# A change to a kernel

A Trainium2 kernel in Tile for eight cores. Each change is traced through the code before it is run; then its result is given, and at the end why.

## The inputs

From the reference program:

~~~python
kernel_name = 'mk_flamingo_gated_d1_seqx_r8_3b777a'
~~~

The reference program's inputs, by name, type and shape, before any split over the cores:

~~~text
x: bfloat16 [4, 256, 128]
ctx_2048: bfloat16 [4, 256, 256]
mask_BxS2_fk1: bfloat16 [4, 256]
g_xattn: bfloat16 [1]
g_ffn: bfloat16 [1]
L0_xattn_W_src: bfloat16 [256, 256]
L0_xattn_b_src: bfloat16 [256]
L0_xattn_W_tgt: bfloat16 [128, 128]
L0_xattn_b_tgt: bfloat16 [128]
L0_xattn_W_out: bfloat16 [128, 256]
L0_xattn_b_out: bfloat16 [128]
L0_ffn_router_w: bfloat16 [128, 8]
L0_ffn_router_b: bfloat16 [8]
L0_ffn_w1: bfloat16 [8, 128, 1024]
L0_ffn_b1: bfloat16 [8, 1024]
L0_ffn_w2: bfloat16 [8, 512, 128]
L0_ffn_b2: bfloat16 [8, 128]
~~~

## The kernel

This version passes the check below.

~~~python
from concourse import bass, mybir
BF = mybir.dt.bfloat16
F32 = mybir.dt.float32
I32 = mybir.dt.int32
I16 = mybir.dt.int16
U32 = mybir.dt.uint32
ALU = mybir.AluOpType
ACT = mybir.ActivationFunctionType
AX = mybir.AxisListType
def input_shard_spec():
    b = ("core_a", "core_b")
    return {
        "x": (b, "hbm", None),
        "ctx_2048": (b, None, None),
        "mask_BxS2_fk1": (b, None),
    }
def kernel(tc, ins, outs):
    nc = tc.nc
    out = outs[0]
    x, ctx, mask = ins["x"], ins["ctx_2048"], ins["mask_BxS2_fk1"]
    g_x, g_f = ins["g_xattn"], ins["g_ffn"]
    W_src, b_src = ins["L0_xattn_W_src"], ins["L0_xattn_b_src"]
    W_tgt, b_tgt = ins["L0_xattn_W_tgt"], ins["L0_xattn_b_tgt"]
    W_out, b_out = ins["L0_xattn_W_out"], ins["L0_xattn_b_out"]
    r_w, r_b = ins["L0_ffn_router_w"], ins["L0_ffn_router_b"]
    w1, b1 = ins["L0_ffn_w1"], ins["L0_ffn_b1"]
    w2, b2 = ins["L0_ffn_w2"], ins["L0_ffn_b2"]
    P = 128
    CAP, CAP_BITS = 48, 0x4240
    V, S, G, T = nc.vector, nc.scalar, nc.gpsimd, nc.tensor
    with tc.sbuf_pool(name="sb", bufs=1) as sb, tc.psum_pool(name="ps", bufs=1) as psp, tc.psum_pool(name="psw", bufs=1) as pswp, tc.manual_schedule():
        def bank(k, dt=F32):
            n = 512 if dt == F32 else 1024
            return psp.tile([P, n], dt, name=f"bank{k}", tag=f"bank{k}")
        def st(shape, dt, name):
            return sb.tile(shape, dt, name=name)
        def mm(out, lhsT, rhs, start, stop):
            T.matmul(out, lhsT=lhsT, rhs=rhs, start=start, stop=stop, skip_group_check=True)
        x_sb = st([P, P], BF, "x_sb")
        ctx_sb = st([P, 2, 256], BF, "ctx_sb")
        wsrc_sb = st([P, 2, 256], BF, "wsrc_sb")
        wtgt_sb = st([P, P], BF, "wtgt_sb")
        wout_sb = st([P, 256], BF, "wout_sb")
        mbc = st([P, 256], BF, "mbc")
        tmbc = st([P, P], BF, "tmbc")
        gg = st([P, 2], BF, "gg")
        bsrc = st([P, 256], BF, "bsrc")
        bq = st([P, 1], BF, "bq")
        bqf = st([P, 1], F32, "bqf")
        bout = st([P, P], BF, "bout")
        rb = st([P, 8], BF, "rb")
        rw = st([P, 8], BF, "rw")
        b1_sb = st([P, 1024], BF, "b1_sb")
        b2_sb = st([P, P], BF, "b2_sb")
        w1_sb = st([P, 8, 1024], BF, "w1_sb")
        w2_sb = st([P, 4, 8, P], BF, "w2_sb")
        ones = st([P, 512], BF, "ones")
        mones = st([P, P], BF, "mones")
        rones = st([P, P], BF, "rones")
        c32 = st([P, 256], BF, "c32")
        ident = st([P, P], BF, "ident")
        ident2 = st([P, P, 2], BF, "ident2")
        sel = st([P, 3, 8, CAP], BF, "sel")
        blk = st([P, 8, 64], BF, "blk")
        tri = st([P, P], BF, "tri")
        pow2 = st([P, 8], BF, "pow2")
        thr = st([P, 8], BF, "thr")
        D = st([P, 8, 64], BF, "D")
        aT = st([P, 4, 8, 64], BF, "aT")
        pm = st([P, 2], F32, "pm")
        pmi = st([P, 2], I32, "pmi")
        iota8 = st([P, 8], F32, "iota8")
        epst = st([P, 1], F32, "epst")
        mone1 = st([P, 2], F32, "mone1")
        vaug = st([P, 2, 8, 17], BF, "vaug")
        nc.scalar.preload_act_table_set("natural_log_exp_and_others")
        V.memset(ones[:], 1.0)
        V.memset(bsrc[:], 0.0)
        V.memset(bout[:], 0.0)
        V.memset(b2_sb[:], 0.0)
        V.memset(b1_sb[:].bitcast(F32), 0.0)
        nc.sync.dma_start(out=x_sb[:], in_=x[0, :, :])
        nc.scalar.dma_start(out=ctx_sb[:], in_=ctx[0, :, :].rearrange("(c p) f -> p c f", p=P))
        nc.scalar.dma_start(out=wsrc_sb[:], in_=W_src[:, :].rearrange("(c p) f -> p c f", p=P))
        nc.scalar.dma_start(out=wtgt_sb[:], in_=W_tgt[:, :])
        pid = nc.sync.partition_id()
        nc.sync.dma_start(out=tmbc[:], in_=mask[0, bass.ds((pid % 2) * P, P)].partition_broadcast(P))
        nc.sync.dma_start(out=gg[:, 0:1], in_=g_x[:].partition_broadcast(P))
        nc.sync.dma_start(out=gg[:, 1:2], in_=g_f[:].partition_broadcast(P))
        nc.sync.dma_start(out=wout_sb[:], in_=W_out[:, :])
        def w1_load(e):
            nc.sync.dma_start(out=w1_sb[:, e : e + 2, :], in_=w1[e : e + 2, :, :].rearrange("e d f -> d e f"))
        w1_load(0)
        nc.sync.dma_start(out=rw[:], in_=r_w[:, :])
        w1_load(2)
        nc.sync.dma_start(out=bout[0:1, :], in_=b_out[:].unsqueeze(0))
        nc.sync.dma_start(out=rb[:], in_=r_b[:].partition_broadcast(P))
        G.memset(ident[:], 1.0)
        G.affine_select(out=ident[:], in_=ident[:], pattern=[[-1, P]], compare_op=ALU.is_equal, fill=0.0, base=0, channel_multiplier=1)
        G.tensor_copy(ident2[:], ident[:].unsqueeze(2).to_broadcast([P, P, 2]))
        G.iota(pmi[:], pattern=[[0, 2]], base=0, channel_multiplier=1)
        G.dma_start(out=mbc[:], in_=mask[0, :].partition_broadcast(P))
        G.dma_start(out=bsrc[0:1, :], in_=b_src[:].unsqueeze(0))
        G.dma_start(out=bq[:], in_=b_tgt[:].unsqueeze(1))
        G.tensor_copy(bqf[:], bq[:])
        nc.sync.dma_start(out=b1_sb[0:8, :], in_=b1[:, :])
        nc.sync.dma_start(out=b2_sb[0:8, :], in_=b2[:, :])
        w1_load(4)
        w1_load(6)
        for c in range(4):
            nc.sync.dma_start(out=w2_sb[:, c, :, :], in_=w2[:, c * P : (c + 1) * P, :].rearrange("e p d -> p e d"))
        V.memset(epst[:], 1e-5)
        V.memset(mone1[:], -1.0)
        V.memset(mones[:], -1.0)
        V.memset(rones[:], 1.0 / P)
        V.memset(c32[:], 1.0 / 32.0)
        V.memset(vaug[:, :, :, 16:17], 1.0)
        cident = st([P, P], BF, "cident")
        V.tensor_scalar(out=cident[:], in0=ident[:], scalar1=-1.0 / P, scalar2=None, op0=ALU.add)
        warm = pswp.tile([P, 512], F32, name="warm")
        def fill(k, n=256, t=None):
            t = warm if t is None else t
            for _ in range(k):
                mm(t[:, 0:n], ones[:, 0:P], ones[:, 0:n], True, True)
        def rstd_of(mv, nm):
            ln = st([P, 1], F32, nm + "_ln")
            rs = st([P, 1], F32, nm + "_rs")
            S.activation(ln[:], mv[:, 1:2], ACT.Ln, bias=epst[:])
            S.activation(rs[:], ln[:], ACT.Exp, scale=-0.5)
            return rs
        ctxT = st([P, 2, 256], BF, "ctxT")
        wkT = st([P, 2, P], BF, "wkT")
        wvT = st([P, 2, P], BF, "wvT")
        wqT = st([P, P], BF, "wqT")
        woT = st([P, 2, P], BF, "woT")
        xnT = st([P, P], BF, "xnT")
        mb = st([P, 256], BF, "mb")
        tmx = st([P, 2, P], BF, "tmx")
        kT = st([P, 256], BF, "kT")
        qx = st([P, 2, P], BF, "qx")
        xn = st([P, P], BF, "xn")
        bs1 = st([P, 6], F32, "bs1")
        mv1 = st([P, 2], F32, "mv1")
        fill(5, 512)
        V.bn_stats(bs1[:], x_sb[:])
        V.bn_aggr(mv1[:], bs1[:])
        V.tensor_scalar(out=pmi[:], in0=pmi[:], scalar1=16, scalar2=None, op0=ALU.bitwise_and)
        V.tensor_scalar(out=pm[:, 1:2], in0=pmi[:, 1:2], scalar1=1.0 / 64.0, scalar2=None, op0=ALU.mult)
        V.tensor_scalar(out=pm[:, 0:1], in0=pm[:, 1:2], scalar1=-1.0, scalar2=0.25, op0=ALU.mult, op1=ALU.add)
        rs1 = rstd_of(mv1, "ln1")
        V.tensor_scalar(out=xn[:], in0=x_sb[:], scalar1=mv1[:, 0:1], scalar2=rs1[:], op0=ALU.subtract, op1=ALU.mult)
        def flip(k, dst_engine, dst, blocks):
            pt = bank(k, BF)
            n = len(blocks) * P
            for i, blk in enumerate(blocks):
                T.transpose(pt[:, i * P : (i + 1) * P], blk, ident[:])
            return lambda: dst_engine(dst, pt[:, 0:n])
        def masked(dst, src):
            V.tensor_tensor(out=dst, in0=src, in1=mbc[:], op=ALU.mult)
        e0 = flip(0, masked, ctxT[:, 0, :], [ctx_sb[:, c, 0:P] for c in range(2)])
        e1 = flip(1, masked, ctxT[:, 1, :], [ctx_sb[:, c, P : 2 * P] for c in range(2)])
        e2a = flip(2, S.copy, wkT[:, 0, :], [wsrc_sb[:, 0, 0:P]])
        e2b = flip(3, S.copy, wkT[:, 1, :], [wsrc_sb[:, 0, P : 2 * P]])
        e4 = flip(4, V.tensor_copy, wqT[:], [wtgt_sb[:]])
        e3 = flip(5, S.copy, xnT[:], [xn[:]])
        e0()
        e1()
        e2a()
        e2b()
        e4()
        e3()
        V.tensor_scalar(out=mb[:], in0=mbc[:], scalar1=0.0, scalar2=-1e30, op0=ALU.is_equal, op1=ALU.mult)
        for i in range(2):
            V.tensor_scalar(out=tmx[:, i, :], in0=tmbc[:], scalar1=pm[:, i : i + 1], scalar2=None, op0=ALU.mult)
        pk = bank(6)[:, 0:256]
        pq = bank(0)[:, 0:P]
        mm(pk, bsrc[:, 0:P], mbc[:], True, False)
        mm(pk, wkT[:, 0, :], ctxT[:, 0, :], False, False)
        mm(pq, wqT[:], xnT[:], True, True)
        mm(pk, wkT[:, 1, :], ctxT[:, 1, :], False, True)
        wo_raw = st([P, 256], BF, "wo_raw")
        pw = bank(5, BF)
        for fc in range(2):
            T.transpose(pw[:, fc * P : (fc + 1) * P], wsrc_sb[:, 1, fc * P : (fc + 1) * P], ident[:])
        for fc in range(2):
            T.transpose(pw[:, 256 + fc * P : 256 + (fc + 1) * P], wout_sb[:, fc * P : (fc + 1) * P], ident[:])
        mx = st([P, 6], F32, "mx")
        mx3 = st([P, 2], BF, "mx3")
        R3 = st([P, P, 2], BF, "R3")
        R = st([P, 3, 2, P], BF, "R")
        at = st([P, 4, 2, 2, P], BF, "at")
        qd = [slice(32 * j, 32 * j + 32) for j in range(4)]
        v1s = [None] * 4
        v2s = [None] * 4
        for j in range(4):
            v1s[j] = bank(1 + j)[:].rearrange("p (i s) -> p i s", i=2)
            mm(v1s[j], c32[qd[j], 0:P], mb[qd[j], :].unsqueeze(1).to_broadcast([32, 2, 256]), True, False)
        S.copy(kT[:], pk)
        eg = st([P, 2], F32, "eg")
        tg = st([P, 2], F32, "tg")
        tgh = st([P, 1], F32, "tgh")
        G.tensor_scalar(out=eg[:], in0=gg[:], scalar1=40.0, scalar2=2.0, op0=ALU.min, op1=ALU.mult)
        S.activation(eg[:], eg[:], ACT.Exp)
        for i in range(2):
            V.scalar_tensor_tensor(out=qx[:, i, :], in0=pq, scalar=bqf[:], in1=tmx[:, i, :], op0=ALU.add, op1=ALU.mult)
        xc = st([P, P], BF, "xc")
        G.tensor_scalar(out=xc[:], in0=x_sb[:], scalar1=mv1[:, 0:1], scalar2=None, op0=ALU.subtract)
        G.tensor_scalar(out=eg[:], in0=eg[:], scalar1=1.0, scalar2=None, op0=ALU.add)
        G.tensor_tensor(out=tg[:], in0=eg[:], in1=mone1[:], op=ALU.pow)
        S.copy(wvT[:].rearrange("p a b -> p (a b)"), pw[:, 0:256])
        S.copy(wo_raw[:], pw[:, 256:512])
        for i in range(2):
            for j in range(4):
                mm(v1s[j][:, i, :], qx[qd[j], i, :], kT[qd[j], :], False, True)
        rwc = st([P, 8], F32, "rwc")
        def scoreT(js):
            for j in js:
                v2s[j] = (warm if j == 3 else bank((6, 0, 5)[j]))[:].rearrange("p (c n) -> p c n", c=2)
            for c in range(2):
                for j in js:
                    mm(v2s[j][:, c, :], mb[qd[j], c * P : (c + 1) * P], c32[qd[j], :], c == 0, False)
            for c in range(2):
                for j in js:
                    mm(v2s[j][:, c, :], kT[qd[j], c * P : (c + 1) * P], qx[qd[j], :, :].rearrange("p i t -> p (i t)"), False, False)
        def rowmax(j):
            V.tensor_reduce(out=mx[:, 2 * j : 2 * j + 2] if j < 3 else mx3[:], in_=v1s[j], axis=AX.X, op=ALU.max)
            if j < 3:
                S.activation(R[:, j, 0, :], ident[:], ACT.Copy, scale=mx[:, 2 * j : 2 * j + 1])
                G.tensor_tensor(out=R[:, j, 1, :], in0=ident[:], in1=mx[:, 2 * j + 1 : 2 * j + 2].to_broadcast([P, P]), op=ALU.mult)
            else:
                V.tensor_tensor(out=R3[:], in0=ident2[:], in1=mx3[:].unsqueeze(1).to_broadcast([P, P, 2]), op=ALU.mult)
        rowmax(0)
        G.tensor_scalar(out=tg[:], in0=tg[:], scalar1=-2.0, scalar2=1.0, op0=ALU.mult, op1=ALU.add)
        rowmax(1)
        scoreT(range(4))
        def sub_exp(j):
            diag = R[:, j, :, :] if j < 3 else R3[:].rearrange("p t i -> p i t")
            for c in range(2):
                mm(v2s[j][:, c, :].rearrange("p (i t) -> p i t", i=2), mones[:], diag, False, True)
            S.activation(at[:, j, :, :, :].rearrange("p c i t -> p c (i t)"), v2s[j], ACT.Exp)
        pv = bank(1)
        for c in range(2):
            mm(pv[:, c * P : (c + 1) * P], mbc[:, c * P : (c + 1) * P], bsrc[:, P:256], c == 0, False)
        for c in range(2):
            for fc in range(2):
                mm(pv[:, c * P : (c + 1) * P], ctxT[:, fc, c * P : (c + 1) * P], wvT[:, fc, :], False, fc == 1)
        for fc in range(2):
            mm(pv[:, 256 + fc * P : 256 + (fc + 1) * P], wout_sb[:, fc * P : (fc + 1) * P], cident[:], False, True)
        sub_exp(0)
        rowmax(2)
        rowmax(3)
        px2 = bank(3)
        mm(px2[:, P : P + 8], cident[:], rw[:], True, True)
        V.tensor_copy(rwc[:], px2[:, P : P + 8])
        V.tensor_copy(vaug[:, :, :, 0:16], pv[:, 0:256].rearrange("p (c h d) -> p c h d", c=2, d=16))
        V.tensor_scalar(out=woT[:].rearrange("p a b -> p (a b)"), in0=wo_raw[:], scalar1=tg[:, 0:1], scalar2=None, op0=ALU.mult)
        boutg = st([P, P], BF, "boutg")
        boutgc = st([P, P], BF, "boutgc")
        bsum = st([P, 1], F32, "bsum")
        V.scalar_tensor_tensor(out=boutg[:], in0=bout[:], scalar=tg[:, 0:1], in1=ones[:, 0:P], op0=ALU.mult, op1=ALU.mult, accum_out=bsum[:])
        seen = st([P, 8], F32, "seen")
        G.memset(tri[:], 1.0)
        G.affine_select(out=tri[:], in_=tri[:], pattern=[[1, P]], compare_op=ALU.is_gt, fill=0.0, base=0, channel_multiplier=-1)
        G.iota(iota8[:], pattern=[[1, 8]], base=0, channel_multiplier=0, allow_small_or_imprecise_dtypes=True)
        G.iota(pow2[:].bitcast(I16), pattern=[[128, 8]], base=127 * 128, channel_multiplier=0)
        G.iota(thr[:].bitcast(I16), pattern=[[128, 8]], base=CAP_BITS, channel_multiplier=0)
        V.tensor_tensor(out=seen[:], in0=iota8[:], in1=thr[:], op=ALU.add)
        rwh = st([P, 2, 8], BF, "rwh")
        G.tensor_copy(rwh[:, 0, :], rwc[:])
        G.tensor_tensor(out=rwh[:, 1, :], in0=rwc[:], in1=rwh[:, 0, :], op=ALU.subtract)
        woTc = st([P, 2, P], BF, "woTc")
        V.tensor_scalar(out=woTc[:].rearrange("p a b -> p (a b)"), in0=pv[:, 256:512], scalar1=tg[:, 0:1], scalar2=None, op0=ALU.mult)
        G.memset(blk[:], 1.0)
        G.affine_select(out=blk[:], in_=blk[:], pattern=[[-1, 8], [0, 64]], compare_op=ALU.is_equal, fill=0.0, base=0, channel_multiplier=1)
        Mg = st([P, 8], F32, "Mg")
        M = st([P, 2, 8], BF, "M")
        def attnv(j):
            for i in range(2):
                for c in range(2):
                    mm(av[:, 2 * j + i, :], at[:, j, c, i, :], vaug[:, c, 2 * j + i, :], j == 0 and i == 0 and c == 0, c == 1)
        sub_exp(1)
        sub_exp(2)
        sub_exp(3)
        px2c = bank(4)
        mm(px2c[:, 0:P], ident[:], xc[:], True, False)
        mm(px2[:, 0:P], ident[:], x_sb[:], True, False)
        pav = bank(2)
        av = pav[:, 0:136].rearrange("p (h d) -> p h d", d=17)
        attnv(0)
        attnv(1)
        pl = bank(0)
        o = 2 * P + 4 * CAP
        lo_, po_, co_, mo_ = (slice(o + 8 * i, o + 8 * i + 8) for i in range(4))
        px2T = bank(5)
        mm(px2T[:, 0:P], x_sb[:], ident[:], True, False)
        mm(px2T[:, 0:P], boutg[:], ones[:, 0:P], False, False)
        mm(px2T[:, 0:P], woT[:, 0, :], xnT[:], False, True)
        for i in range(2):
            mm(pl[:, mo_], wout_sb[:, P : 2 * P], rwh[:, i, :], i == 0, i == 1)
        mm(px2[:, 0:P], ones[:, 0:P], boutg[:], False, False)
        mm(px2[:, 0:P], xnT[:], woT[:, 0, :], False, False)
        nc.scalar.preload_act_table_set("sqrt_and_others")
        attnv(2)
        attnv(3)
        x2T = st([P, P], F32, "x2T")
        V.tensor_scalar(out=Mg[:], in0=pl[:, mo_], scalar1=tg[:, 0:1], scalar2=None, op0=ALU.mult)
        G.tensor_copy(M[:, 0, :], Mg[:])
        G.tensor_tensor(out=M[:, 1, :], in0=Mg[:], in1=M[:, 0, :], op=ALU.subtract)
        G.iota(sel[:, 0, :, :].bitcast(I16), pattern=[[128, 8], [1, CAP]], base=134 * 128, channel_multiplier=0)
        G.tensor_scalar(out=tgh[:], in0=tg[:, 1:2], scalar1=0.5, scalar2=None, op0=ALU.mult)
        G.tensor_scalar(out=b2_sb[:], in0=b2_sb[:], scalar1=2.0, scalar2=None, op0=ALU.mult)
        G.memset(D[:, :, CAP:64], 0.0)
        identp = st([P, P], BF, "identp")
        G.memset(aT[:, :, :, CAP:64], 0.0)
        mm(px2c[:, 0:P], xnT[:], woTc[:, 0, :], False, False)
        fill(3)
        upd = st([P, 8, 16], BF, "upd")
        rc = st([P, 8], F32, "rc")
        V.reciprocal(rc[:].unsqueeze(2), av[:, :, 16:17])
        V.tensor_tensor(out=upd[:], in0=av[:, :, 0:16], in1=rc[:].unsqueeze(2).to_broadcast([P, 8, 16]), op=ALU.mult)
        updT = st([P, P], BF, "updT")
        flipped = flip(6, V.tensor_copy, updT[:], [upd[:].rearrange("p h d -> p (h d)")])
        V.scalar_tensor_tensor(out=boutgc[:], in0=bsum[:].to_broadcast([P, P]), scalar=-1.0 / P, in1=boutg[:], op0=ALU.mult, op1=ALU.add)
        V.tensor_copy(x2T[:], px2T[:, 0:P])
        flipped()
        fill(1)
        mm(px2c[:, 0:P], ones[:, 0:P], boutgc[:], False, False)
        mm(px2c[:, 0:P], updT[:], woTc[:, 1, :], False, True)
        mm(px2[:, 0:P], updT[:], woT[:, 1, :], False, True)
        for i in range(2):
            mm(pl[:, lo_], updT[:], M[:, i, :], i == 0, False)
        mm(pl[:, lo_], x2T[:], rwc[:], False, True)
        sq = st([P, P], BF, "sq")
        va = st([P, 1], F32, "va")
        sd2 = st([P, 1], F32, "sd2")
        rs2 = st([P, 1], F32, "rs2")
        S.activation(sq[:], px2c[:, 0:P], ACT.Square, scale=P**-0.5, accum_out=va[:])
        S.activation(sd2[:], va[:], ACT.Sqrt, bias=epst[:])
        x2 = st([P, P], F32, "x2")
        S.copy(x2[:], px2[:, 0:P])
        h = [bank(1), bank(5), bank(2), bank(6), bank(4), bank(3)]
        def seed(t, c, two):
            f0 = two * 512 + c * P
            mm(t[:, 0 : 8 * CAP].rearrange("p (e s) -> p e s", s=CAP), b1_sb[:, f0 : f0 + P], blk[:, :, 0:CAP], True, False)
        def yseed(y, first):
            for k in range(4):
                mm(y[k // 2][:, (k % 2) * P : (k % 2 + 1) * P], blk[:, 2 * k : 2 * k + 2, :].rearrange("p e s -> p (e s)"), b2_sb[:], k in first, False)
        y = [pl, warm]
        for q in range(2):
            for two in range(2):
                f0 = two * 512
                mm(
                    h[q][:, two * 4 * CAP : (two + 1) * 4 * CAP].rearrange("p (e s) -> p e s", s=CAP),
                    b1_sb[:, f0 : f0 + P], blk[:, 4 * q : 4 * q + 4, 0:CAP], two == 0, False,
                )
        for k in range(2, 4):
            seed(h[k], k // 2, k % 2)
        x2n = st([P, P], BF, "x2n")
        lg = st([P, 8], F32, "lg")
        V.scalar_tensor_tensor(out=lg[:], in0=rb[:], scalar=sd2[:], in1=pl[:, lo_], op0=ALU.mult, op1=ALU.add)
        V.reciprocal(rs2[:], sd2[:])
        S.activation(x2n[:], px2c[:, 0:P], ACT.Copy, scale=rs2[:])
        nc.scalar.preload_act_table_set("exp_and_others")
        x2hi = st([P, P], BF, "x2hi")
        x2lo = st([P, P], BF, "x2lo")
        G.tensor_copy(x2hi[:], x2[:])
        G.tensor_copy(identp[:].rearrange("p (g i k) -> p i g k", g=2, k=4), ident[:].rearrange("p (i g k) -> p i g k", g=2, k=4))
        G.tensor_tensor(out=x2lo[:], in0=x2[:], in1=x2hi[:], op=ALU.subtract)
        G.iota(sel[:, 1, :, :].bitcast(I16), pattern=[[128, 8], [1, CAP]], base=134 * 128 + CAP, channel_multiplier=0)
        G.memset(sel[:, 2, :, :], 0.0)
        G.iota(sel[:, 2, :, 0 : min(CAP, P - 2 * CAP)].bitcast(I16), pattern=[[128, 8], [1, min(CAP, P - 2 * CAP)]], base=134 * 128 + 2 * CAP, channel_multiplier=0)
        mm(pl[:, po_], ones[:, 0:P], pow2[:], False, False)
        yseed(y, (2,))
        m8 = st([P, 8], F32, "m8")
        i8 = st([P, 8], U32, "i8")
        V.max(m8[:], lg[:])
        V.max_index(i8[:], m8[:], lg[:])
        ohw = st([P, 8], BF, "ohw")
        V.scalar_tensor_tensor(out=ohw[:], in0=iota8[:], scalar=i8[:, 0:1], in1=pow2[:], op0=ALU.is_equal, op1=ALU.mult)
        mm(pl[:, po_], tri[:], ohw[:], False, True)
        mm(pl[:, co_], ones[:, 0:P], ohw[:], False, True)
        fill(2, 256, h[5])
        seed(h[4], 2, 0)
        seed(h[5], 2, 1)
        key8 = st([P, 8], F32, "key8")
        key = st([P, 1], F32, "key")
        V.scalar_tensor_tensor(out=key8[:], in0=iota8[:], scalar=i8[:, 0:1], in1=pl[:, po_], op0=ALU.is_equal, op1=ALU.mult, accum_out=key[:])
        xs = st([P, 8, CAP], BF, "xs")
        th = [st([P, 8 * CAP], BF, f"th{c}") for c in range(4)]
        DT = st([P, 4, P], BF, "DT")
        yb = st([P, 4, P], BF, "yb")
        cnt8 = st([1, 8], F32, "cnt8")
        over = st([1, 2], F32, "over")
        def place(p, q):
            V.tensor_scalar(out=D[:, 4 * q : 4 * q + 4, 0:CAP], in0=sel[:, p, 4 * q : 4 * q + 4, :], scalar1=key[:], scalar2=None, op0=ALU.is_equal)
        def pick(t, q, first=False):
            mm(t.rearrange("p (e s) -> p e s", s=CAP), x2n[:], D[:, 4 * q : 4 * q + 4, 0:CAP], first, True)
        def xs_of(eng, t, q):
            eng(xs[:, 4 * q : 4 * q + 4, :].rearrange("p e s -> p (e s)"), t)
        def dtr(ts, first=False):
            for k in range(4):
                mm(ts[k][:, 8 * CAP : 8 * CAP + P], D[:, 2 * k : 2 * k + 2, :].rearrange("p e s -> p (e s)"), ident[:], first, True)
        def by_piece(ap):
            return ap.rearrange("p (g i k) -> p i g k", g=2, k=4)
        def in_order(ap):
            return ap.rearrange("p (i g k) -> p i g k", g=2, k=4)
        def dt_of(ts, DT, ks=range(4)):
            for k in ks:
                S.activation(by_piece(DT[:, k, :]), in_order(ts[k][:, 8 * CAP : 8 * CAP + P]), ACT.Copy, scale=tgh[:])
        def up_half(c, t, two, es=range(8)):
            f0 = two * 512 + c * P
            for e in es:
                mm(t[:, e * CAP : (e + 1) * CAP], w1_sb[:, e, f0 : f0 + P], xs[:, e, :], False, e == 7)
        def up(c, hg, ha):
            up_half(c, hg, 1)
            up_half(c, ha, 0)
        def tanh(c, hg, es):
            cols = slice(es[0] * CAP, (es[-1] + 1) * CAP)
            S.activation(th[c][:, cols], hg[:, cols], ACT.Tanh, scale=0.5)
        def gate(c, ha, es):
            cols = slice(es[0] * CAP, (es[-1] + 1) * CAP)
            V.scalar_tensor_tensor(
                out=aT[:, c, es[0] : es[-1] + 1, 0:CAP], in0=th[c][:, cols].rearrange("p (e s) -> p e s", s=CAP), scalar=1.0,
                in1=ha[:, cols].rearrange("p (e s) -> p e s", s=CAP), op0=ALU.add, op1=ALU.mult,
            )
        def glu(c, hg, ha):
            tanh(c, hg, range(8))
            gate(c, ha, range(8))
        def down(c, y, es=(0, 5, 2, 7, 4, 1, 6, 3)):
            for e in es:
                k, r = e // 2, 64 * (e % 2)
                mm(y[k // 2][r : r + 64, (k % 2) * P : (k % 2 + 1) * P], aT[:, c, e, :], w2_sb[:, c, e, :], False, c == 3)
        def y_of(eng, y, q, yb):
            eng(yb[:, 2 * q : 2 * q + 2, :].rearrange("p k d -> p (k d)"), y[q][:, 0 : 2 * P])
        px = [t[:, 2 * P : 2 * P + 4 * CAP] for t in y]
        lo, hi = range(4), range(4, 8)
        V.scalar_tensor_tensor(out=cnt8[:], in0=pl[0:1, co_], scalar=1.0, in1=thr[0:1, :], op0=ALU.mult, op1=ALU.is_gt, accum_out=over[:, 0:1])
        for q in range(2):
            place(0, q)
        ET = mybir.EngineType
        full = nc.values_load(over[0:1, 0:1].bitcast(I32), engines=[ET.PE, ET.DVE, ET.Activation])
        for q in range(2):
            pick(px[q], q)
        dts = h[2:6]
        dtr(dts)
        xs_of(S.copy, px[0], 0)
        xs_of(V.tensor_copy, px[1], 1)
        dt_of(dts, DT, (2,))
        V.scalar_tensor_tensor(out=cnt8[:], in0=pl[0:1, co_], scalar=0.5, in1=thr[0:1, :], op0=ALU.mult, op1=ALU.is_gt, accum_out=over[:, 1:2])
        for q in range(2):
            for two in (1, 0):
                for e in range(4 * q, 4 * q + 4):
                    o = two * 4 * CAP + (e % 4) * CAP
                    mm(h[q][:, o : o + CAP], w1_sb[:, e, two * 512 : two * 512 + P], xs[:, e, :], False, e % 4 == 3)
            half = slice(q * 4 * CAP, (q + 1) * 4 * CAP)
            S.activation(th[0][:, half], h[q][:, 4 * CAP : 8 * CAP], ACT.Tanh, scale=0.5)
            V.scalar_tensor_tensor(
                out=aT[:, 0, 4 * q : 4 * q + 4, 0:CAP], in0=th[0][:, half].rearrange("p (e s) -> p e s", s=CAP), scalar=1.0,
                in1=h[q][:, 0 : 4 * CAP].rearrange("p (e s) -> p e s", s=CAP), op0=ALU.add, op1=ALU.mult,
            )
        up(1, h[3], h[2])
        glu(1, h[3], h[2])
        up(2, h[5], h[4])
        tanh(2, h[5], range(8))
        a2 = st([P, 4 * CAP], BF, "a2")
        S.copy(a2[:], h[4][:, 4 * CAP : 8 * CAP])
        t2 = th[2][:, 4 * CAP : 8 * CAP]
        V.tensor_scalar(out=t2, in0=t2, scalar1=1.0, scalar2=None, op0=ALU.add)
        gate(2, h[4], lo)
        G.tensor_tensor(out=aT[:, 2, 4:8, 0:CAP], in0=t2.rearrange("p (e s) -> p e s", s=CAP), in1=a2[:].rearrange("p (e s) -> p e s", s=CAP), op=ALU.mult)
        seed(h[0], 3, 1)
        up_half(3, h[0], 1)
        tanh(3, h[0], lo)
        tanh(3, h[0], hi)
        seed(h[1], 3, 0)
        up_half(3, h[1], 0)
        gate(3, h[1], lo)
        gate(3, h[1], hi)
        dt_of(dts, DT, (0, 1, 3))
        down(0, y)
        down(1, y)
        down(2, y, (0, 1, 2, 3))
        down(3, y, (0, 1, 2, 3))
        down(2, y, (4, 5, 6, 7))
        down(3, y, (4, 5, 6, 7))
        pz = h[0]
        mm(pz[:, 0:P], identp[:], x2hi[:], True, False)
        mm(pz[:, 0:P], identp[:], x2lo[:], False, False)
        y_of(S.copy, y, 0, yb)
        y_of(V.tensor_copy, y, 1, yb)
        for k in range(4):
            mm(pz[:, 0:P], DT[:, k, :], yb[:, k, :], False, k == 3)
        DT2 = st([P, 4, P], BF, "DT2")
        yb2 = st([P, 4, P], BF, "yb2")
        more = st([P, P], F32, "more")
        def again(p):
            for q in range(2):
                place(p, q)
                pick(h[4 + q][:, 0 : 4 * CAP], q, True)
                xs_of(V.tensor_copy, h[4 + q][:, 0 : 4 * CAP], q)
            dtr((h[4], h[5], h[1], h[2]), True)
            dt_of((h[4], h[5], h[1], h[2]), DT2)
            yseed(y, (0, 2))
            for c in range(4):
                seed(h[2], c, 1)
                seed(h[1], c, 0)
                up(c, h[2], h[1])
                glu(c, h[2], h[1])
                down(c, y)
            y_of(S.copy, y, 0, yb2)
            y_of(V.tensor_copy, y, 1, yb2)
            for k in range(4):
                mm(h[3][:, 0:P], DT2[:, k, :], yb2[:, k, :], k == 0, k == 3)
            S.copy(more[:], h[3][:, 0:P])
            V.tensor_tensor(out=pz[:, 0:P], in0=pz[:, 0:P], in1=more[:], op=ALU.add)
        with tc.If(full != 0, preferred_fallthrough_block=False):
            again(1)
            fuller = nc.values_load(over[0:1, 1:2].bitcast(I32), engines=[ET.PE, ET.DVE, ET.Activation])
            with tc.If(fuller != 0, preferred_fallthrough_block=False):
                again(2)
        fin = st([P, P], BF, "fin")
        S.copy(fin[:], pz[:, 0:P])
        every = [st([P, 4, P], BF, f"every{g}") for g in range(2)]
        with tc.collective(replica_groups=[list(range(8))], shared_outs=[e[:] for e in every], sems=2) as cc:
            for g in range(2):
                cc.remote_dma_broadcast_einops(
                    every[g][:], fin[64 * g : 64 * g + 64, :], remote_sem=cc.sems[g], repeat="R (i k) d -> S (R i) k d", sizes={"k": 4}
                )
            for g in range(2):
                cc.wait_inc(cc.sems[g], 16, acquire=[every[g][:]])
        rows = out[:, :, :].rearrange("b s d -> (b s) d").rearrange("(p g k) d -> g p (k d)", g=2, k=4)
        for g in range(2):
            nc.sync.dma_start(out=rows[g], in_=every[g][:].rearrange("p k d -> p (k d)"))
~~~

## The check

Each version is built for the chip and then run in the instruction-level simulator with its race detector on. The run must end, and the outputs must be finite and agree with the reference within bounds. A version can fail by a data race, a semaphore race, a deadlock, NaN or inf, wrong values, a read of memory that it has not written, or a refusal by the build. The simulator fills memory that was never written with NaN and refuses most reads of bytes that still belong to an earlier tile. Tile gives a tile its slot at its first write; tiles of one tag take their slots in the order in which the code first writes them, while other ready work may be reordered; a deadlock over slots is found when the kernel is built. The race detector takes semaphore waits and drains, with what follows from them, as order. Queue order serves between TensorE's matmuls and transposes, except in the row-tile case below; on another engine it does not order a compute instruction's write after an earlier compute instruction's read, whatever the distance. It also counts as data races, when nothing orders them, two engines on one PSUM bank and 32-partition quadrant, reads included; two matmuls from different row tiles of one tiling mode into one bank and quadrant; and two Pool instructions in which different Q7 cores both read or both write the same 16 partitions, the cores being counted from each operand's start partition. A wait on an engine's compute instruction covers its earlier compute instructions. Most reads of SBUF or PSUM bytes last written under another tensor's name are refused, padding included.

## Change 1, to the kernel above

~~~diff
--- before.py
+++ after.py
@@ -184,10 +184,13 @@
             T.transpose(pw[:, fc * P : (fc + 1) * P], wsrc_sb[:, 1, fc * P : (fc + 1) * P], ident[:])
         for fc in range(2):
             T.transpose(pw[:, 256 + fc * P : 256 + (fc + 1) * P], wout_sb[:, fc * P : (fc + 1) * P], ident[:])
-        mx = st([P, 6], F32, "mx")
-        mx3 = st([P, 2], BF, "mx3")
-        R3 = st([P, P, 2], BF, "R3")
-        R = st([P, 3, 2, P], BF, "R")
+        mx = st([P, 2, 2], F32, "mx")
+        mxb = st([P, 2, 2], BF, "mxb")
+        Rb = st([P, 2, P, 2], BF, "Rb")
+        R = st([P, 2, 2, P], BF, "R")
+        sc3 = st([P, 2, 256], BF, "sc3")
+        sc3b = st([P, 2, 128], BF, "sc3b")
+        sc3c = st([P, 2, 64], BF, "sc3c")
         at = st([P, 4, 2, 2, P], BF, "at")
         qd = [slice(32 * j, 32 * j + 32) for j in range(4)]
         v1s = [None] * 4
@@ -223,18 +226,20 @@
                 for j in js:
                     mm(v2s[j][:, c, :], kT[qd[j], c * P : (c + 1) * P], qx[qd[j], :, :].rearrange("p i t -> p (i t)"), False, False)
         def rowmax(j):
-            V.tensor_reduce(out=mx[:, 2 * j : 2 * j + 2] if j < 3 else mx3[:], in_=v1s[j], axis=AX.X, op=ALU.max)
-            if j < 3:
-                S.activation(R[:, j, 0, :], ident[:], ACT.Copy, scale=mx[:, 2 * j : 2 * j + 1])
-                G.tensor_tensor(out=R[:, j, 1, :], in0=ident[:], in1=mx[:, 2 * j + 1 : 2 * j + 2].to_broadcast([P, P]), op=ALU.mult)
-            else:
-                V.tensor_tensor(out=R3[:], in0=ident2[:], in1=mx3[:].unsqueeze(1).to_broadcast([P, P, 2]), op=ALU.mult)
+            V.tensor_reduce(out=mx[:, j, :] if j < 2 else mxb[:, 0, :], in_=v1s[j], axis=AX.X, op=ALU.max)
+            for i in range(2 if j < 2 else 0):
+                S.activation(R[:, j, i, :], ident[:], ACT.Copy, scale=mx[:, j, i : i + 1])
+        def diagb(j):
+            V.tensor_tensor(out=Rb[:, j - 2, :, :], in0=ident2[:], in1=mxb[:, j - 2, :].unsqueeze(1).to_broadcast([P, P, 2]), op=ALU.mult)
+        S.copy(sc3[:], v1s[3])
+        G.tensor_tensor(out=sc3b[:], in0=sc3[:, :, 0:128], in1=sc3[:, :, 128:256], op=ALU.max)
+        G.tensor_tensor(out=sc3c[:], in0=sc3b[:, :, 0:64], in1=sc3b[:, :, 64:128], op=ALU.max)
         rowmax(0)
         G.tensor_scalar(out=tg[:], in0=tg[:], scalar1=-2.0, scalar2=1.0, op0=ALU.mult, op1=ALU.add)
         rowmax(1)
         scoreT(range(4))
         def sub_exp(j):
-            diag = R[:, j, :, :] if j < 3 else R3[:].rearrange("p t i -> p i t")
+            diag = R[:, j, :, :] if j < 2 else Rb[:, j - 2, :, :].rearrange("p t i -> p i t")
             for c in range(2):
                 mm(v2s[j][:, c, :].rearrange("p (i t) -> p i t", i=2), mones[:], diag, False, True)
             S.activation(at[:, j, :, :, :].rearrange("p c i t -> p c (i t)"), v2s[j], ACT.Exp)
@@ -248,7 +253,9 @@
             mm(pv[:, 256 + fc * P : 256 + (fc + 1) * P], wout_sb[:, fc * P : (fc + 1) * P], cident[:], False, True)
         sub_exp(0)
         rowmax(2)
-        rowmax(3)
+        V.tensor_reduce(out=mxb[:, 1, :], in_=sc3c[:], axis=AX.X, op=ALU.max)
+        diagb(2)
+        diagb(3)
         px2 = bank(3)
         mm(px2[:, P : P + 8], cident[:], rw[:], True, True)
         V.tensor_copy(rwc[:], px2[:, P : P + 8])
~~~

### Trace

1. Hunks in order.
 - Hunk 1: `mx` becomes [P,2,2] F32. `mx3`, `R3` and the three-slot `R` go. `mxb` [P,2,2] BF, `Rb` [P,2,P,2] BF, `R` [P,2,2,P] BF, `sc3` [P,2,256], `sc3b` [P,2,128] and `sc3c` [P,2,64] (all BF) arrive.
 - Hunk 2: `rowmax` handles j=0,1 with F32 maxima and two ScalarE scalings, and j=2 with a bf16 maximum only. `diagb` is new. Bank 4 (`v1s[3]`) is copied by ScalarE to `sc3`, then folded twice on Pool. `sub_exp` picks from `R` or `Rb`.
 - Hunk 3: `rowmax(3)` becomes a VectorE reduce of `sc3c`, followed by `diagb(2)` and `diagb(3)`.

2. Shapes and indices. For j=0, `mx[:, 0, :]` is [P,2], matching the reduce of [P,2,256] along X. The scales `mx[:, 0, 0:1]` and `mx[:, 0, 1:2]` are [P,1]. For j=1 the second row is used, so index 1 of 2 is the top. For j=2, `mxb[:, 0, :]` receives the maxima and `range(0)` emits no scaling. For j=3, `mxb[:, 1, :]` comes from a reduce of [P,2,64]. `Rb[:, j - 2]` is slot 0 or 1, [P,P,2], equal in shape to `ident2` and to the broadcast of `mxb`. Its view `p t i -> p i t` gives [P,2,P], which is what the matmul output `p (i t) -> p i t` asks for. No index runs past its tile.

3. Each new tile's first read after its writer:
 - `sc3`: written whole by `S.copy(sc3[:], v1s[3])`, 2×256 elements, read by the first Pool max over columns 0:128 and 128:256.
 - `sc3b`: written whole (2×128), read as 0:64 and 64:128.
 - `sc3c`: written whole (2×64), read by the late reduce.
 - `mxb`: slot 0 by `rowmax(2)`, slot 1 by the late reduce, both ahead of `diagb(2)` and `diagb(3)`.
 - `R`: four slices by ScalarE, (0,0), (0,1), (1,0), (1,1); read by `sub_exp(0)` and `sub_exp(1)`.
 - `Rb`: both slots by VectorE before `sub_exp(2)` and `sub_exp(3)`, which stand far below hunk 3.
 No other line names `mx3`, `R3` or a third slot of `R`, so nothing stale remains.

4. Are the values the same? Formerly j=3 took the F32 maximum of 256 scores and rounded it to bf16 in `mx3`. Now every score is rounded to bf16 first and the maximum follows. Rounding is monotone, so the maximum of the rounded scores is the rounded maximum. The folds cover 0:128 against 128:256, then 0:64 against 64:128, then 64 columns: all 256 keys for each of two i. For j=2 the F32 maximum was scaled into bf16 `R` by a one or a zero; now it is rounded to bf16 first, with the same entry on the diagonal. A masked score of about -1e30 is finite in bf16, so 0 times it is zero rather than NaN. The subtracted maxima do not change.

5. Does bank 4 meet two engines at once? Writers of `v1s[3]` are the `c32` matmul and the two score matmuls for j=3, all issued before the new copy. The copy therefore waits on TensorE through its tracked read. While it reads bank 4, VectorE reads bank 1 for `rowmax(0)`, a different bank. The next user of the tag is `px2c = bank(4)`, first written by `mm(px2c[:, 0:P], ident[:], xc[:], True, False)` after `sub_exp(3)`. That new tile must wait for the release of the old one, whose accessors now include the ScalarE copy in place of the VectorE reduce. Besides, `sub_exp(3)` needs `Rb`, which needs `sc3c`, which needs the copy, so the dataflow gives the same order.

6. Banks 1, 2 and 3. `rowmax(0)` still reads bank 1 before `pv = bank(1)`. `rowmax(1)` reads bank 2 before `pav`. `rowmax(2)` reads bank 3 before `px2 = bank(3)`, whose first matmul depends on that read. The removed VectorE read was of bank 4 alone, so its loss takes no wait away from bank 3.

7. Can a cycle form? ScalarE's order is `wo_raw`, `sc3`, four scalings, then the Exp of `sub_exp(0)`. The `sc3` copy needs only score matmuls, which need `qx` and `kT`, both earlier. The scalings need VectorE reduces 0 and 1. TensorE's `scoreT` needs bank 5 freed by the `wvT` and `wo_raw` copies, which precede `sc3`. Pool's folds need `sc3`; before them stand `xc`, `eg` and `tg`, whose inputs are older. VectorE's late reduce needs Pool's second fold, which waits on nothing VectorE does later. Every arrow points backward in program order, and no loop closes.

8. Pool legality and overlap. Both folds read and write SBUF, so the Trainium skill's rule that GpSimd cannot touch PSUM is respected; the evacuation is done by ScalarE. All operands start at partition 0, so each core keeps its own 16 partitions in both folds and in the neighbouring `tg` operations. The read of `sc3b` after its write is a tracked dependency on one tile. The max is an elementwise two-input op; the Trainium skill counts elementwise max as slow on GPSIMD rather than illegal.

9. VectorE and ScalarE legality. The late reduce is bf16 in, bf16 out, with max rather than a sum, and the previous code already reduced max into bf16 `mx3`. `diagb` has the form of the old `R3` product. No tile among these is overwritten after a read, so a write-after-read question does not arise. Is `Copy` in the loaded table set? The Trainium skill has copy as filler in every set, which settles the ScalarE copies.

10. Space: removed bytes are 24+4+512+1536 = 2076 per partition; added are 16+8+1024+1024+1024+512+256 = 3864. Growth is under 2 KiB, against large tiles such as `w1_sb` at 16 KiB and `w2_sb` at 8 KiB, with about 208 KiB usable.

11. Weighing: no fault was met. The riskiest new access is the ScalarE read of bank 4 in `S.copy(sc3[:], v1s[3])`; it follows the score matmuls by dataflow and is finished before `px2c` because `sub_exp(3)` consumes its result through `diagb(3)`. The values match by monotone rounding. The forecast is a pass, with a small remainder for a build rule on Pool's max that no line here exercises.

Verdict before the run: it passes the check (chance of passing: 90 in 100).

### Result

The version was refused by the build.

~~~text
AssertionError: tensor_tensor on nc.gpsimd: max with in0 dt.bfloat16, in1 dt.bfloat16 and out dt.bfloat16 has no Pool-engine datapath: with a floating-point out the Pool engine runs only pow, or add, subtract and mult on floating-point inputs (neuron-cc: NCC_IBIR766 "the Pool engine only supports pow/add/subtract/mult for float TensorTensor", or NCC_IXCG966 / NCC_IXCG083 when in0 is a 32- or 64-bit integer); use nc.vector.tensor_tensor
~~~

## Trying a fix

The build refuses a `tensor_tensor` on `nc.gpsimd` whose op is max and whose in0, in1 and out are bfloat16: with a floating-point out, Pool runs only pow, add, subtract and mult. Change 1 added two such lines, the folds `G.tensor_tensor(out=sc3b[:], ...)` and `G.tensor_tensor(out=sc3c[:], ...)`; `sc3`, `sc3b` and `sc3c` are all BF. The message stops at one instruction, likely the first fold, but the second breaks the same rule. The other printed `G.tensor_tensor` lines use pow, mult or subtract. A repair has to give both maxima to an engine that has them, and the message names `nc.vector.tensor_tensor`. Placed just before the reduce of `sc3c`, they keep the early copy out of bank 4 and do not hold `rowmax(0)` behind ScalarE's copy.

~~~diff
--- before.py
+++ after.py
@@ -233,6 +233,4 @@
             V.tensor_tensor(out=Rb[:, j - 2, :, :], in0=ident2[:], in1=mxb[:, j - 2, :].unsqueeze(1).to_broadcast([P, P, 2]), op=ALU.mult)
         S.copy(sc3[:], v1s[3])
-        G.tensor_tensor(out=sc3b[:], in0=sc3[:, :, 0:128], in1=sc3[:, :, 128:256], op=ALU.max)
-        G.tensor_tensor(out=sc3c[:], in0=sc3b[:, :, 0:64], in1=sc3b[:, :, 64:128], op=ALU.max)
         rowmax(0)
         G.tensor_scalar(out=tg[:], in0=tg[:], scalar1=-2.0, scalar2=1.0, op0=ALU.mult, op1=ALU.add)
@@ -254,4 +252,6 @@
         sub_exp(0)
         rowmax(2)
+        V.tensor_tensor(out=sc3b[:], in0=sc3[:, :, 0:128], in1=sc3[:, :, 128:256], op=ALU.max)
+        V.tensor_tensor(out=sc3c[:], in0=sc3b[:, :, 0:64], in1=sc3b[:, :, 64:128], op=ALU.max)
         V.tensor_reduce(out=mxb[:, 1, :], in_=sc3c[:], axis=AX.X, op=ALU.max)
         diagb(2)
~~~

No max is left on Pool, and both folds read and write SBUF from partition 0. The chain from `sc3` through `sc3b` and `sc3c` to `mxb` is tracked, and `sc3`, `sc3b` and `sc3c` are each written once. The folds wait only for a ScalarE copy that stands earlier, so no cycle forms; no bytes are added. The values stay those of the 256 rounded scores. What remains is a later fault that the refusal hid, which looks unlikely. Chance of passing: 92 in 100.

The patched version passed the check.

The run confirms that the two folds were all the build refused, and that the rest of change 1 passes the check with them on VectorE; the patched version was not run on a chip. The patch cures the fault. It gives up Pool's share of the maximum and any overlap of the folds with VectorE work. Two `V.` lines where the folds first stood, ahead of `rowmax(0)`, look possible too, but that placement was not run.

## Why change 1 failed

The op of a Pool `tensor_tensor` is bound by its output's dtype, and the rule comes from the message itself. Before the change these lines were safe because the key maximum was a `V.tensor_reduce` for every j, and Pool's part of `rowmax` was a product with `op=ALU.mult`. The refusal turns on the op, its dtypes and the engine: the same arithmetic on VectorE is accepted.

On a chip. The build refuses this version, so no program exists and nothing reaches a chip.

The trace in hindsight. Step 8 went wrong. It closed Pool legality with "the Trainium skill counts elementwise max as slow on GPSIMD rather than illegal". The engine-selection row of the Trainium skill's GPSIMD Engine Reference sends elementwise add, mul and max to VectorE for a speed reason; step 8 read a permission into a comparison of speed. Memory space and core partitions were tested, but the op was not. Step 11 kept "a build rule on Pool's max" as a remainder and still forecast a pass.

The printed code gave a hint, though no proof: every Pool `tensor_tensor` in the passing kernel uses mult, subtract or pow, and both new folds bring `ALU.max`. The one Pool `op0=ALU.min` stands in a `tensor_scalar`, a different instruction.

Step 10's byte counts recount correctly, and step 4's monotone rounding is sound. The patched version keeps the `sc3` copy of steps 3 and 5, the sizes and the values.

To carry over. When a change puts a `tensor_tensor` on the Pool engine with a floating-point out, check the op itself: only pow, or add, subtract and mult on floating-point inputs, is accepted, so a bf16 max must go to VectorE.
